# A change to a kernel

A Trainium2 kernel in raw Bass for eight cores. Each change is traced through the code before it is run; then its result is given, and at the end why.

## The inputs

From the reference program:

~~~python
kernel_name = 'mk_sandwich_d2_jaxref_r8_2bdd86'
~~~

The reference program's inputs, by name, type and shape, before any split over the cores:

~~~text
L0_attn_x: float32 [8, 512, 128]
L0_attn_Wq: float32 [128, 128]
L0_attn_gq: float32 [128]
L0_attn_bq: float32 [128]
L0_attn_Wk: float32 [128, 128]
L0_attn_gk: float32 [128]
L0_attn_bk: float32 [128]
L0_attn_Wv: float32 [128, 128]
L0_attn_gv: float32 [128]
L0_attn_bv: float32 [128]
L0_attn_Wp: float32 [128, 128]
L0_attn_bp: float32 [128]
L0_ffn_gate_w: float32 [16, 128]
L0_ffn_w1: float32 [16, 64, 128]
L0_ffn_w2: float32 [16, 128, 64]
L0_ffn_sfc1: float32 [256, 128]
L0_ffn_sfc2: float32 [256, 128]
L0_ffn_sfc3: float32 [128, 256]
L1_attn_W_Q: float32 [128, 128]
L1_attn_W_K: float32 [128, 128]
L1_attn_W_V: float32 [128, 128]
L1_attn_W_K_prime: float32 [128, 128]
L1_attn_W_O: float32 [128, 128]
L1_attn_alpha: float32 []
L1_ffn_wqkv: float32 [2, 128, 1536]
L1_ffn_q_scale: float32 [2, 64]
L1_ffn_k_scale: float32 [2, 64]
L1_ffn_wo: float32 [2, 512, 128]
L1_ffn_ln_g: float32 [2, 128]
L1_ffn_ln_b: float32 [2, 128]
L1_ffn_w1: float32 [2, 128, 682]
L1_ffn_b1: float32 [2, 682]
L1_ffn_w2: float32 [2, 341, 128]
L1_ffn_b2: float32 [2, 128]
~~~

## The kernel

This version passes the check below. Parts that the changes do not touch are left out, as marked.

~~~python
from contextlib import ExitStack
import numpy as np
import concourse.bass as bass
from concourse import mybir
ALU = mybir.AluOpType
ACT = mybir.ActivationFunctionType
AX = mybir.AxisListType
F32 = mybir.dt.float32
F32R = mybir.dt.float32r
BF16 = mybir.dt.bfloat16
U32 = mybir.dt.uint32
P = 128
B, N, D = 8, 512, 128
T = N // P
TILES = B * T
REST = TILES - T
CHUNKS = 4
CHUNK = REST // CHUNKS
EPS = 1e-5
NEG = -1e30
EXPERTS, HID_E, SHARED = 16, 64, 256
UNITS = SHARED // P + EXPERTS * HID_E // P
HEADS, HD = 16, 8
G = HEADS // 4
LAYERS, LH, LD = 2, 8, 64
INNER = LH * LD
PAIRS = LH // 2
BACK = 64
HID_F = 341
FF = [(0, 128), (128, 128), (256, HID_F - 256)]
def build(nc, x, wl0, gb, bp, gate, ew_a, ew_u, ew_d, wl1, alpha, wqkv, qks, wo, lngb, fw1, fb1, fw2, fb2,
          c_mat, c_sel, c_band, c_small, c_rot, c_place, out):
    ctx = ExitStack()
    with ctx:
        def sb(name, shape, dt=F32):
            return ctx.enter_context(nc.sbuf_tensor(name, shape, dt))
        def signal(name):
            return ctx.enter_context(nc.semaphore(name))
        ps = ctx.enter_context(nc.psum_tensor("ps", [P, 8, 512], F32))
        arena = ctx.enter_context(nc.sbuf_tensor("arena", [P, 8192], F32))
        arena2 = ctx.enter_context(nc.sbuf_tensor("arena2", [P, TILES * (D + 1)], F32))
        def part(start, *dims, arena=arena):
            names = "abcdef"[:len(dims)]
            size = int(np.prod(dims))
            flat = arena[:, start:start + size]
            if len(dims) == 1:
                return flat
            return flat.rearrange(f"p ({' '.join(names)}) -> p {' '.join(names)}", **dict(zip(names, dims)))
# ... lines 49 to 76 left out
        ident_r = sb("ident_r", [P, P], F32R)
# ... lines 78 to 129 left out
        q_max = sb("q_max", [P, G, N], F32R)
# ... lines 131 to 133 left out
        mx = sb("mx", [P, 2, T, P], F32R)
# ... lines 135 to 215 left out
        s_vps = signal("s_vps")
        s_vaug = signal("s_vaug")
        s_proj = signal("s_proj")
        s_ones = signal("s_ones")
# ... lines 220 to 224 left out
        s_aps = signal("s_aps")
        s_amax = signal("s_amax")
        s_mps = signal("s_mps")
        s_shift = signal("s_shift")
        s_sps = signal("s_sps")
        s_exp = signal("s_exp")
        s_pv = signal("s_pv")
        s_oT = signal("s_oT")
        s_ops = signal("s_ops")
        s_onrm = signal("s_onrm")
        s_att = signal("s_att")
        s_lout = signal("s_lout")
# ... lines 237 to 266 left out
        f_down = signal("f_down")
        s_final = signal("s_final")
        s_out = signal("s_out")
        out_rows = out.rearrange("(t p) d -> p t d", p=P)
        FIRST_LOADS = [(mats[:], c_mat), (w0[:], wl0)]
        LOADS = {
            "norm": [(gb_sb[:], gb), (bp_sb[:], bp)],
            "moe": [(gate_sb[:], gate), (sel_f, c_sel), (wa_sb[:], ew_a), (wu_sb[:], ew_u), (wd_sb[:], ew_d)],
            "staged": [(band_f, c_band), (rot_in, c_rot), (qks_sb[:], qks), (place_in, c_place),
                       (alpha_sb[:, 0:1], alpha)],
            "heads": [(w1_sb[:], wl1)],
            "local": [(wqkv_sb[:], wqkv), (wo_sb[:], wo),
                      (lngb_sb[:], lngb), (fw1_sb[:], fw1), (fb1_sb[:], fb1), (fw2_sb[:], fw2), (fb2_sb[:], fb2)],
        }
        FIRST_LOADED = 16 * len(FIRST_LOADS)
        LOADED = {use: 16 * len(loads) for use, loads in LOADS.items()}
        block = ctx.enter_context(nc.Block())
        STEPS = 2 * G
        STEP = 8
        EXP_AFTER = STEP + 2
        EXPS = STEP * STEPS
        BODIES = EXPS + EXP_AFTER + 6
        ALL_FIVE = -(-2 * (EXPS - EXP_AFTER) // 3) * 3
        def exp_bank(m):
            return m % 3 if m < ALL_FIVE else (m - ALL_FIVE) % 5
        KINDS = (1, 0, 2)
        TERMS = ((0, 0, 1), (0, 1, 0), (0, 1, 0))
        KIND_BANK = (0, 1, 1)
        SPREAD = 16 * 3
        TILE = 8
        AT = dict(project_k=-19, project_q=-16, project_v=-12, turn_k=-8, turn_q=-8, mask=-7, scores=-6, probs0=2,
                  probs1=4, weigh=7, output=8,
                  squares_k=-14, squares_q=-13, values=-2, copy_k=-5, copy_q=-4, exps0=-1, exps1=1, copy_probs0=6,
                  copy_probs1=6, heads=9,
                  rotate_k=-17, sums=-15, rotate_q=-14, scale_k=-13, max0=-6, max1=-2, sum0=-1, sum1=1, added=7,
                  norm_k=-15, rows_q=-14, norm_q=-12, norm0=-3, norm1=-2)
        HALF_AT = dict(turn_rows=(-20, -4), shift=(16, 43), turn_normed=(25, 51), up0=(26, 54), up1=(30, 56),
                       up2=(32, 57), down0=(36, 59), down1=(44, 63), down2=(45, 63),
                       copy_rows=(-21, 1), copy_normed=(27, 49), gelu0=(30, 57), gelu1=(39, 60), gelu2=(43, 62),
                       moments=(18, 36), normed=(20, 44), hid0=(26, 53), hid1=(28, 54), hid2=(35, 56),
                       bias=(34, 51), rows=(37, 62), last_moments=(52, 63), last_normed=(52, 66), last_added=(57, 79),
                       rstd=(18, 38), last_rstd=(61, 79))
        LAYER_SLOTS = 67
        FIRST, LAST = -21, 80
        H2 = N // 2
        sum_bank, up_bank = (0, 7), (1, 3)
        def timetable():
            return [(l, s - l * LAYER_SLOTS) for s in range(FIRST, (LAYERS - 1) * LAYER_SLOTS + LAST)
                    for l in range(LAYERS) if FIRST <= s - l * LAYER_SLOTS < LAST]
        def tile_at(n, op):
            t, r = divmod(n - AT[op], TILE)
            return t if r == 0 and 0 <= t < T else None
        def half_at(n, op):
            return HALF_AT[op].index(n) if n in HALF_AT[op] else None
        def half_no(l, t, e):
            return 2 * (l * T + t) + e + 1
        def half_norm_no(l, h):
            return 5 + 2 * l + h
        def last_norm_no(h):
            return 5 + 2 * LAYERS + h
        def turn_no(l, what, h):
            if what:
                return 5 + 4 * l + (2 if l + 1 < LAYERS else 1) * h
            return 3 + h if l == 0 else 2 + 4 * l + 2 * h
        def tiles_before(k):
            return T * (k - 1) if k <= 2 else 2 * T + 2 * (k - 3)
        def chunk_no(l, h, c):
            return 6 * l + 3 * h + c
        @block.sync
        def _(sp):
            def store_out():
                for h in range(2):
                    half = slice(2 * h, 2 * h + 2)
                    sp.wait_ge(s_final, h + 1)
                    sp.dma_start(out_rows[:, half, :], xc[:, half, :]).then_inc(s_out, 16)
            sp.dma_start(x_in[:, :, :], x[:, 0:T, :]).then_inc(p_own, 16)
            for c in range(CHUNKS):
# ... lines 344 to 348 left out
            def spread(g, kind):
                dst = q_max[:, g, :] if kind == 0 else kk[:, g, kind - 1, :]
                for r in range(3):
                    src = (near, left)[TERMS[kind][r]]
                    sp.dma_start(dst[r:P:4, :].bitcast(F32), src[32 * g:32 * g + 32, kind, :].bitcast(F32))\
                        .then_inc(s_spread[g][kind], 16)
# ... lines 355 to 370 left out
        def _(pool):
# ... lines 372 to 396 left out
            pool.wait_ge(s_disp, 1)
            pool.memset(mx[:, :, :, :].bitcast(F32), 0.0)
            pool.tensor_copy(ident_r[:, :], ident)
            pool.tensor_copy(place[:, :, :], place_in[:, :, :])
# ... lines 401 to 409 left out
            def rstd(k, m=T):
                dst = ln_rs2 if k in (2, 4) else ln_rs
                pool.wait_ge(s_var, k)
                pool.tensor_tensor(dst[:, 0:m], ln_ve[:, 0:m], half_neg[:, 0:m], ALU.pow).then_inc(s_rstd, 1)
# ... lines 414 to 419 left out
            rstd(2)
            pool.wait_ge(s_amax, 16)
            pool.tensor_copy(band[:, :, :], band_f[:, :, :])
            H = LD // 2
# ... lines 424 to 433 left out
            for g in range(G - 1):
                pool.wait_ge(s_onrm, 2 * g + 2)
                first, second = (o_nrm[:, i, :, :].rearrange("p (t j) d -> p t (j d)", t=T) for i in range(2))
                pool.tensor_tensor(att[:, :, 32 * g:32 * g + 32], first, second, ALU.add).then_inc(s_att, 1)
            rstd(3)
            rstd(4)
            def inverse_norms(l, t, c):
                pool.wait_ge(l_ss, l * T + t + 1)
                pool.tensor_tensor(rn[:, t, c, :], ssq[:, c, :], half_neg[:, 0:LH], ALU.pow)\
                    .then_inc((l_rnq, l_rnk)[c], 1)
            def q_rows(l, t):
                i = l * T + t + 1
                pool.wait_ge(l_qprod, i)
                if i >= 2:
                    pool.wait_ge(l_qps, i - 1)
                pool.tensor_tensor(qk_rows[:, 0, :], rq[:, 0, :], rq[:, 1, :], ALU.add).then_inc(l_qrow, 1)
            def norm_probs(l, t, e):
                pool.wait_ge(l_r, half_no(l, t, e))
                pool.tensor_tensor(l_p[:, e:LH:2, :], l_p[:, e:LH:2, :],
                                   l_rec[:, e:LH:2].unsqueeze(2).to_broadcast([P, PAIRS, P]), ALU.mult)\
                    .then_inc(l_pn, 1)
            for l, n in timetable():
# ... lines 456 to 473 left out
                h = half_at(n, "last_rstd")
                if h is not None and l == LAYERS - 1:
                    rstd(last_norm_no(h), 2)
        @block.scalar
        def _(act):
# ... lines 479 to 501 left out
            def columns(k, dst):
                act.wait_ge(s_turned, k)
                act.copy(dst, ps[:, 0, :]).then_inc(s_cols, 1)
# ... lines 505 to 518 left out
            def rounded(kind):
                act.wait_ge(s_proj, KINDS.index(kind) + 1)
                act.copy(near[:, kind, :], ps[:, KIND_BANK[kind], :]).then_inc(s_near, 1)
            def shifts(s):
                act.wait_ge(s_mps, s + 1)
                act.copy(q_exp[:, s % 2, :], ps[:, 7, :]).then_inc(s_shift, 1)
            def weighed(s):
                act.wait_ge(s_pv, 8 * (s + 1))
                if s >= 1:
                    act.wait_ge(s_ops, s)
                act.copy(oT[:, :], ps[:, 6, :]).then_inc(s_oT, 1)
            def exps(e, done=None):
                w, jp = divmod(e, 2)
                if jp == 0 and w >= 3:
                    act.wait_ge(s_pv, 2 * (w - 2))
                for i in range(2):
                    m = 2 * e + i
                    if i == 1 and done is not None:
                        weighed(done)
                    act.wait_ge(s_sps, m + 1)
                    act.activation(prob[:, w % 3, 2 * jp + i, :], ps[:, exp_bank(m), :], ACT.Exp,
                                   scale=HD ** -0.5).then_inc(s_exp, 1)
            def placed(i):
                act.wait_ge(s_placed, i + 1)
                dst = (kk[:, 0, 0, :], q_max[:, 0, :])[i]
                act.activation(dst, ps[:, (2, 6)[i], :], ACT.Identity, bias=(k_ones[:, 0:1], 0.0)[i]).then_inc(s_first, 1)
            rounded(KINDS[0])
            rounded(KINDS[1])
            act.wait_ge(s_ones, 1)
            placed(0)
            placed(1)
            rounded(KINDS[2])
            act.activation(scratch[:, :], zero, ACT.Exp)
            act.wait_ge(s_vone, 1)
            act.wait_ge(s_vps, 1)
            act.copy(v_aug[:, :, :, 0:HD], ps[:, 7, :].rearrange("p (t h d) -> p t h d", t=T, d=HD))\
                .then_inc(s_vaug, 1)
            for k in range(BODIES):
                e, s, r = k - EXP_AFTER, k // STEP - 1, k % STEP
                done = s - 1 if r == 4 and s >= 1 else None
                if 0 <= e < EXPS:
                    exps(e, done)
                elif done is not None:
                    weighed(done)
                if r == 0 and 0 <= s < STEPS:
                    shifts(s)
            columns(2, xT[:, :])
            act.wait_ge(s_zero, 1)
            act.wait_ge(s_w["local"], LOADED["local"])
            def columns_late(l, h):
                act.wait_ge(s_turned, turn_no(l, 0, h))
                act.copy(hT[0:64, H2 * h:H2 * h + H2], ps[0:64, sum_bank[h], H2:N])
                w = H2 - h
                act.copy(hT[64:P, H2 * h + 1:H2 * h + 1 + w], ps[64:P, sum_bank[h], H2:H2 + w])\
                    .then_inc(s_cols, 1)
            def normed_columns(l, h):
                act.wait_ge(s_turned, turn_no(l, 1, h))
                act.activation(xT[:, H2 * h:H2 * h + H2], ps[:, sum_bank[h], 0:H2], ACT.Identity,
                               bias=lngb_sb[:, l, 1:2], scale=lngb_sb[:, l, 0:1]).then_inc(s_cols, 1)
            def gelu(l, h, c):
                i, m = chunk_no(l, h, c), FF[c][1]
                act.wait_ge(f_up, i + 1)
                if i >= 2:
                    act.wait_ge(f_hid, i - 1)
                act.activation(act_h[0:m, i % 2, 0:H2], ps[0:m, up_bank[h] + c % 2, 0:H2], ACT.Gelu,
                               bias=fb1_sb[0:m, l, 1, c:c + 1]).then_inc(f_act, 1)
            def squares(l, t, c):
                i = l * T + t + 1
                if i >= 2:
                    act.wait_ge(l_ss, i - 1)
                act.wait_ge(l_qkv, 3 * (i - 1) + (2, 1)[c])
                act.activation(sq[:, c, :], ps[:, c, :], ACT.Square).then_inc(l_sq, 1)
            def values(l, t):
                i = l * T + t + 1
                act.wait_ge(l_qkv, 3 * i)
                act.copy(v_loc[:, t, :], ps[:, 2, :]).then_inc(l_v, 1)
            def turned_k(l, t):
                act.wait_ge(l_kps, l * T + t + 1)
                windows = kT[:, :, t * P:(t + 2) * P].rearrange("p a (b c) -> p a b c", c=64)
                act.copy(windows[:, :, 0:4:3, :], ps[:, 5, :].rearrange("p (a w c) -> p a w c", a=PAIRS, c=64))\
                    .then_inc(l_kT, 1)
            def turned_q(l, t):
                act.wait_ge(l_qps, l * T + t + 1)
                act.copy(qT[:, t % 2, :, :].rearrange("p a n -> p (a n)"), ps[:, 6, :]).then_inc(l_qT, 1)
            def turned_probs(l, t, e):
                act.wait_ge(l_pps, half_no(l, t, e))
                if t >= 1:
                    act.wait_ge(l_pv, l * T + t)
                act.copy(l_pT[:, e, :, :].rearrange("p a n -> p (a n)"), ps[:, 5 + e, :]).then_inc(l_pT_in, 1)
            def exps(l, t, e):
                act.wait_ge(l_max, half_no(l, t, e))
                if t >= 1:
                    act.wait_ge(l_pps, half_no(l, t - 1, e))
                for a in range(PAIRS):
                    h = 2 * a + e
                    last = act.activation(l_p[:, h, :], ps[:, 3 + e, a * P:(a + 1) * P], ACT.Exp,
                                          bias=l_nb[:, h:h + 1], scale=l_sc[:, t % 2, h:h + 1])
                last.then_inc(l_exp, 1)
            def heads_out(l, t):
                act.wait_ge(l_pv, l * T + t + 1)
                act.copy(l_oT[:, :, :].rearrange("p a n -> p (a n)"), ps[:, 7, :]).then_inc(l_o, 1)
            columns_late(0, 0)
            columns_late(0, 1)
            for l, n in timetable():
# ... lines 623 to 628 left out
                h = half_at(n, "copy_rows")
                if h is not None and l >= 1:
                    columns_late(l, h)
                t = tile_at(n, "copy_probs0")
# ... lines 633 to 660 left out
                for c in range(len(FF)):
                    h = half_at(n, f"gelu{c}")
                    if h is not None:
                        gelu(l, h, c)
                        if c == len(FF) - 1 and h == 1 and l + 1 < LAYERS:
                            act.activation(scratch[:, :], zero, ACT.Exp)
        @block.vector
        def _(dve):
            H = LD // 2
            def in_banks(first, second):
                return [ps[:, (first, second)[t // 2], t % 2 * P:(t % 2 + 1) * P] for t in range(T)]
            def moments(src, var, ready=None, count=0):
                for t in range(T):
                    if ready is not None and t % 2 == 0:
                        dve.wait_ge(ready, count + t // 2 + 1)
                    dve.bn_stats(ln_st[:, t, :], src[t])
                dve.drain()
                for t in range(T):
                    dve.bn_aggr(ln_mv[:, t, :], ln_st[:, t, :])
                dve.drain()
                dve.tensor_scalar(ln_ve[:, :], ln_mv[:, :, 1], EPS, None, ALU.add).then_inc(var, 1)
            def normed(src, dst, rows=None):
                for t in range(T):
                    tile = dve.tensor_scalar(dst[:, t, :], src[:, t, :], ln_mv[:, t, 0:1], ln_rs2[:, t:t + 1],
                                             ALU.subtract, ALU.mult)
                    if rows:
                        tile.then_inc(rows, 1)
                dve.drain()
            def residual_norm(k, src, ready, count, x_old, shifted, x_new, dst, var, rstd, rows):
                moments(src, var, ready, count)
                for t in range(T):
                    dve.scalar_tensor_tensor(shifted[:, t, :], src[t], ln_mv[:, t, 0:1], x_old[:, t, :],
                                             ALU.subtract, ALU.mult, accum_out=ln_cov[:, t:t + 1])
                dve.drain()
                dve.tensor_scalar(ln_cov[:, :], ln_cov[:, :], 2.0 / D, None, ALU.mult)
                dve.drain()
                dve.wait_ge(rstd, k)
                dve.scalar_tensor_tensor(ln_ve[:, :], ln_rs[:, :], -EPS, ln_cov[:, :], ALU.mult, ALU.add)
                dve.drain()
                dve.tensor_tensor(ln_ve[:, :], ln_ve[:, :], ln_rs[:, :], ALU.mult)
                dve.drain()
                dve.tensor_tensor(ln_ve[:, :], ln_ve[:, :], x_vk[:, :], ALU.add).then_inc(var, 1)
                for t in range(T):
                    dve.scalar_tensor_tensor(shifted[:, t, :], src[t], ln_rs[:, t:t + 1], x_old[:, t, :],
                                             ALU.mult, ALU.add)
                dve.tensor_tensor(ln_nm[:, :], ln_mv[:, :, 0], ln_rs[:, :], ALU.mult)
                dve.drain()
                dve.tensor_tensor(ln_mv[:, :, 0], ln_nm[:, :], x_mu[:, :], ALU.add)
                dve.drain()
                dve.wait_ge(rstd, k + 1)
                normed(shifted, dst, rows)
                for t in range(T):
                    dve.tensor_scalar(x_new[:, t, :], shifted[:, t, :], ln_nm[:, t:t + 1], None, ALU.subtract)
                dve.tensor_scalar(x_vk[:, :], ln_ve[:, :], 1.0, None, ALU.add)
                dve.drain()
# ... lines 716 to 720 left out
            def rest_stats(c):
                r = slice(c * CHUNK, (c + 1) * CHUNK)
                dve.wait_ge(p_rest[c], 16)
                for t in range(c * CHUNK, (c + 1) * CHUNK):
                    dve.bn_stats(r_st[:, t, :], x_rest[:, t, :])
                dve.drain()
                for t in range(c * CHUNK, (c + 1) * CHUNK):
                    dve.bn_aggr(r_mv[:, t, :], r_st[:, t, :])
                dve.drain()
                dve.tensor_scalar(r_ve[:, r], r_mv[:, r, 1], EPS, None, ALU.add).then_inc(p_var, 1)
# ... lines 731 to 764 left out
            def rows_ready(tiles):
                dve.drain().then_inc(s_rows, tiles)
# ... lines 767 to 784 left out
            def unit(n):
                dve.wait_ge(s_silu, n + 1)
                if n >= 2:
                    dve.wait_ge(s_down, n - 1)
                dve.tensor_tensor(hid[:, n % 2, :], ps[:, 3 + n % 2, :], act_h[:, n % 2, :], ALU.mult)\
                    .then_inc(s_hid, 1)
# ... lines 791 to 796 left out
            E = EXPERTS
# ... lines 798 to 809 left out
            def remainder(kind):
                dve.wait_ge(s_near, KINDS.index(kind) + 1)
                dve.tensor_tensor(left[:, kind, :], ps[:, KIND_BANK[kind], :], near[:, kind, :].bitcast(F32), ALU.subtract)\
                    .then_inc(s_left, 1)
            def maxima(n):
                s, qt, j = n // 16, n // 4 % 4, n % 4
                if s >= 2 and n % 16 == 0:
                    dve.wait_ge(s_mps, s - 1)
                dve.wait_ge(s_aps, n + 1)
                c = 32 * j + 3 + 4 * (s % 2)
                dve.tensor_reduce(mx[:, s % 2, qt, c:c + 1], ps[:, 3 + n % 3, :], AX.X, ALU.max,
                                  negate=True).then_inc(s_amax, 1)
            def output(s):
                g, a = divmod(s, 2)
                dve.wait_ge(s_ops, s + 1)
                if s >= 2 and a == 0:
                    dve.wait_ge(s_att, g)
                o = ps[:, 7, :].rearrange("p (u c) -> p u c", c=32)
                dve.reciprocal(rec[:, :], o[:, :, HD])
                dve.drain()
                dve.scalar_tensor_tensor(o_nrm[:, a, :, :], o[:, :, 0:HD], alpha_sb[:, a:a + 1],
                                         rec[:, :].unsqueeze(2).to_broadcast([P, T * 4, HD]), ALU.mult, ALU.mult)\
                    .then_inc(s_onrm, 1)
                if a == 1 and g == G - 1:
                    dve.drain()
                    first, second = (o_nrm[:, i, :, :].rearrange("p (t j) d -> p t (j d)", t=T) for i in range(2))
                    dve.tensor_tensor(att[:, :, 32 * g:32 * g + 32], first, second, ALU.add)
            dve.wait_ge(c_heads, 1)
            remainder(KINDS[0])
            remainder(KINDS[1])
            for k in range(BODIES):
                s, r = k // STEP - 1, k % STEP
                if k == 1:
                    remainder(KINDS[2])
                if k < EXPS:
                    maxima(2 * k)
                    maxima(2 * k + 1)
                if r == 7 and s >= 1:
                    output(s - 1)
            dve.wait_ge(s_att, G - 1)
            rows_ready(T)
            residual_norm(3, in_banks(1, 3), s_lout, 0, xb, o_rows, xc, y, s_var, s_rstd, s_rows)
            def half_moments(l, h):
                dve.wait_ge(l_shps, 2 * l + h + 1)
                for i in range(2):
                    dve.bn_stats(half_st[:, i, 0, :], rows_of[l][:, 2 * h + i, 0:64])
                    dve.bn_stats(half_st[:, i, 1, :], ps[:, up_bank[h], 64 * i:64 * i + 64])
                dve.drain()
                for i in range(2):
                    dve.bn_aggr(ln_mv[:, i, :], half_st[:, i, :, :].rearrange("p a s -> p (a s)"))
                dve.drain()
                dve.tensor_scalar(ln_ve[:, 0:2], ln_mv[:, 0:2, 1], EPS, None, ALU.add).then_inc(s_var, 1)
            def half_normed(l, h):
                dve.wait_ge(s_rstd, half_norm_no(l, h))
                for i in range(2):
                    for dst, src in ((xn[:, 2 * h + i, 0:64], rows_of[l][:, 2 * h + i, 0:64]),
                                     (xn[:, 2 * h + i, 64:P], ps[:, up_bank[h], 64 * i:64 * i + 64])):
                        last = dve.tensor_scalar(dst, src, ln_mv[:, i, 0:1], ln_rs[:, i:i + 1],
                                                 ALU.subtract, ALU.mult)
                    last.then_inc(s_rows, 1)
                dve.drain()
            def hidden(l, h, c):
                i, m = chunk_no(l, h, c), FF[c][1]
                dve.wait_ge(f_act, i + 1)
                if i >= 2:
                    dve.wait_ge(f_down, i - 1)
                dve.scalar_tensor_tensor(hid[0:m, i % 2, 0:H2], ps[0:m, up_bank[h] + c % 2, H2:N],
                                         fb1_sb[0:m, l, 0, c:c + 1], act_h[0:m, i % 2, 0:H2],
                                         ALU.add, ALU.mult).then_inc(f_hid, 1)
            def bias_added(l, h):
                src, dst = (v[:, 2 * h:2 * h + 2, :] for v in (rows_of[l], rows_of[l + 1]))
                dve.tensor_tensor(dst, src, fb2_sb[:, l, :].unsqueeze(1).to_broadcast([P, 2, D]), ALU.add)
            def ff_rows(l, h):
                dst = rows_of[l + 1][:, 2 * h:2 * h + 2, :]
                dve.drain()
                dve.wait_ge(f_down, chunk_no(l, h, 2) + 1)
                dve.tensor_tensor(dst, dst, ps[:, sum_bank[h], 0:H2].rearrange("p (t d) -> p t d", t=2), ALU.add)
                if l + 1 < LAYERS:
                    rows_ready(2)
                else:
                    dve.drain()
            def sums(l, t):
                i = l * T + t + 1
                dve.wait_ge(l_sq, 2 * i)
                if i >= 2:
                    dve.wait_ge(l_rnq, i - 1)
                dve.tensor_reduce(ssq[:, :, :], sq[:, :, :].rearrange("p i (h d) -> p i h d", d=LD), AX.X, ALU.add)
                dve.drain()
                dve.tensor_scalar(ssq[:, :, :], ssq[:, :, :], 1e-24, None, ALU.max).then_inc(l_ss, 1)
            def rotated(l, t, c):
                i = l * T + t + 1
                dve.wait_ge(l_sq, 2 * i - c)
                if i >= 2:
                    dve.wait_ge((l_qrow, l_krow)[c], i - 1)
                pa, pb = (rq[:, i, :].rearrange("p (h d) -> p h d", d=LD) for i in range(2)) if c == 0 else (ra, rb)
                src = ps[:, c, :].rearrange("p (h d) -> p h d", d=LD)
                cos = rot[:, l, 2 * c, t, :].unsqueeze(1).to_broadcast([P, LH, LD])
# ... lines 907 to 911 left out
                if c == 0:
                    last.then_inc(l_qprod, 1)
                else:
                    dve.drain()
                    dve.tensor_tensor(ra[:, :, :], ra[:, :, :], rb[:, :, :], ALU.add).then_inc(l_kread, 1)
            def scaled_k(l, t):
                i = l * T + t + 1
                dve.wait_ge(l_rnk, i)
                if i >= 2:
                    dve.wait_ge(l_kps, i - 1)
                dve.tensor_tensor(qk_rows[:, 1, :].rearrange("p (h d) -> p h d", d=LD), ra[:, :, :],
                                  rn[:, t, 1, :].unsqueeze(2).to_broadcast([P, LH, LD]), ALU.mult)\
                    .then_inc(l_krow, 1)
            def local_scale(l, t):
                dve.wait_ge(l_rnq, l * T + t + 1)
                dve.tensor_scalar(l_sc[:, t % 2, :], rn[:, t, 0, :], 8.0, None, ALU.mult)
            def local_max(l, t, e):
                r = slice(e, LH, 2)
                dve.wait_ge(l_s, half_no(l, t, e))
                dve.tensor_reduce(l_mx[:, r], ps[:, 3 + e, :].rearrange("p (a c) -> p a c", a=PAIRS), AX.X, ALU.max,
                                  negate=True)
                dve.drain()
                dve.tensor_tensor(l_nb[:, r], l_mx[:, r], l_sc[:, t % 2, r], ALU.mult).then_inc(l_max, 1)
            def reciprocals(l, t, e):
                r = slice(e, LH, 2)
                dve.wait_ge(l_exp, half_no(l, t, e))
                dve.tensor_reduce(l_sum[:, r], l_p[:, r, :], AX.X, ALU.add)
                dve.drain()
                dve.reciprocal(l_rec[:, r], l_sum[:, r]).then_inc(l_r, 1)
            def last_moments(h):
                for i in range(2):
                    dve.bn_stats(ln_st[:, i, :], y[:, 2 * h + i, :])
                dve.drain()
                for i in range(2):
                    dve.bn_aggr(ln_mv[:, i, :], ln_st[:, i, :])
                dve.drain()
                dve.tensor_scalar(ln_ve[:, 0:2], ln_mv[:, 0:2, 1], EPS, None, ALU.add).then_inc(s_var, 1)
            def last_normed(h):
                dve.wait_ge(s_rstd, last_norm_no(h))
                for i in range(2):
                    dve.tensor_scalar(xn[:, 2 * h + i, :], y[:, 2 * h + i, :], ln_mv[:, i, 0:1],
                                      ln_rs[:, i:i + 1], ALU.subtract, ALU.mult)
                dve.drain()
            def last_added(h):
                half = slice(2 * h, 2 * h + 2)
                dve.tensor_tensor(xc[:, half, :], xc[:, half, :], xn[:, half, :], ALU.add).then_inc(s_final, 1)
            def output_added(l, t):
                dve.wait_ge(l_wo, l * T + t + 1)
                dve.tensor_tensor(rows_of[l][:, t, :], rows_of[l][:, t, :], ps[:, 7, 0:D], ALU.add)\
                    .then_inc(l_res, 1)
# ... lines 962 to 1020 left out
        def _(pe):
            def turn(src, dst, rows=None, count=0):
                for t in range(T):
                    if rows:
                        pe.wait_ge(rows, count + (t + 1))
                    last = pe.transpose(dst[:, t * P:(t + 1) * P], src[:, t, :], ident)
                return last
            def stir(bank, times):
                for _ in range(times):
                    pe.matmul(ps[:, bank, :], calm[:, 0:P], calm[:, :], start=True, stop=True)
            pe.wait_ge(s_w0, FIRST_LOADED)
            pe.wait_ge(p_one, 1)
            def gram(i):
                last = pe.matmul(ps[:, 4, 0:D + 1], xn_all[:, i, 0:D], xn_all[:, i, :],
                                 start=(i == 0), stop=(i == TILES - 1))
                return last
# ... lines 1037 to 1048 left out
            last.then_inc(p_gram, 1)
            stir(0, 1)
            pe.wait_ge(p_cov, 1)
            for i in range(3):
                pe.matmul(ps[:, 6, i:i + 1], w0[:, i, :], cov[:, D:D + 1], start=True, stop=True)
            pe.matmul(ps[:, 5, 0:3 * D], cov[:, 0:D], w0[:, 0:3, :].rearrange("p i d -> p (i d)"),
                      start=True, stop=True).then_inc(p_wcov, 1)
            stir(0, 2)
            pe.wait_ge(p_prod, 1)
            for i in range(3):
                last = pe.matmul(ps[:, 7, i:i + 1], wcov[:, i, :], one, start=True, stop=True)
            last.then_inc(p_diag, 1)
            stir(0, 16)
            pe.wait_ge(s_sig, 1)
            for t in range(T):
                last = pe.transpose(ps[:, 3, t * P:(t + 1) * P], sig[:, 2, t * P:(t + 1) * P], ident)
            last.then_inc(a_turned, 1)
            stir(0, 3)
            pe.wait_ge(a_cols, 1)
            for t in range(T):
# ... lines 1069 to 1071 left out
            for bank in (3, 5):
                pe.matmul(ps[:, bank, 0:2 * P], ident, bp_sb[:, :].unsqueeze(1).to_broadcast([P, 2, D]),
                          start=True, stop=False, skip_group_check=True)
            pe.wait_ge(s_vv, 1)
            pe.matmul(ps[:, 4, P:2 * P], vv[:, :], w0[:, 3, :], start=True, stop=True).then_inc(s_vvwps, 1)
            stir(0, 1)
            pe.wait_ge(s_vvw, 1)
            pe.wait_ge(s_qk, 1)
            for t in range(T):
                last = pe.matmul(ps[:, (3, 5)[t // 2], t % 2 * P:(t % 2 + 1) * P], sig[:, 0, t * P:(t + 1) * P],
                                 vvw[:, :], start=False, stop=True, skip_group_check=True)
                if t % 2 == 1:
                    last.then_inc(s_oput, 1)
            def turn_rows(k, src):
                turn(src, ps[:, 0, :], s_rows, tiles_before(k)).then_inc(s_turned, 1)
            stir(0, 10)
            pe.wait_ge(a_var, 1)
            stir(0, 10)
            pe.wait_ge(a_var, 2)
            stir(0, 5)
            turn(xn, ps[:, 0, :], a_rows).then_inc(a_turned, 1)
            stir(7, 2)
            pe.wait_ge(a_cols, 2)
            pe.wait_ge(s_w["moe"], LOADED["moe"])
# ... lines 1096 to 1100 left out
            def down(n):
                pe.wait_ge(s_hid, n + 1)
                for t in range(T):
                    last = pe.matmul(ps[:, (7, 6)[t // 2], t % 2 * P:(t % 2 + 1) * P],
                                     hid[:, n % 2, t * P:(t + 1) * P], wd_sb[:, n, :],
                                     start=(n == 0 and t % 2 == 0), stop=(n == UNITS - 1), skip_group_check=True)
                    if t == T - 1 or n == UNITS - 1 and t % 2 == 1:
                        last.then_inc(s_down, 1)
            for n in range(UNITS):
# ... lines 1110 to 1118 left out
                if n < 2:
                    last = pe.matmul(ps[:, 3 + n % 2, :], wu_sb[:, n, :], xT[:, :], start=True, stop=True)
                else:
                    if n == 2:
                        pe.wait_ge(s_dispT, 1)
# ... lines 1124 to 1127 left out
            down(UNITS - 1)
            stir(0, 8)
            pe.wait_ge(s_var, 1)
            stir(0, 10)
            pe.wait_ge(s_var, 2)
            stir(0, 5)
            turn_rows(1, xn)
            stir(5, 3)
            pe.wait_ge(s_cols, 1)
            pe.wait_ge(c_heads, 1)
            pe.wait_ge(s_w["heads"], LOADED["heads"])
            def project_heads(kind):
                pe.matmul(ps[:, KIND_BANK[kind], :], w1_sb[:, kind, :], xT[:, :], start=True, stop=True).then_inc(s_proj, 1)
            def scores_for_maxima(n):
                s, qt, j = n // 16, n // 4 % 4, n % 4
                g, a = divmod(s, 2)
                r = slice(32 * j, 32 * j + 32)
                if n % 16 == 0:
                    if g == 0:
                        pe.wait_ge(s_first, 2)
                    else:
                        pe.wait_ge(s_spread[g][0], SPREAD)
                    if g or a:
                        pe.wait_ge(s_spread[g][1 + a], SPREAD)
                if n >= 3:
                    pe.wait_ge(s_amax, n - 2)
                pe.matmul(ps[:, 3 + n % 3, :], q_max[r, g, qt * P:(qt + 1) * P], kk[r, g, a, :],
                          start=True, stop=True).then_inc(s_aps, 1)
            def turn_maxima(s):
                g, a = divmod(s, 2)
                stir(7, 2)
                pe.matmul(ps[:, 7, :], ident_r[:, :], q_max[:, g, :], start=True, stop=False, skip_group_check=True)
                pe.wait_ge(s_amax, 16 * (s + 1))
                for qt in range(T):
                    last = pe.matmul(ps[:, 7, qt * P:(qt + 1) * P], mx[:, a, qt, :], ident_r[:, :],
                                     start=False, stop=True, skip_group_check=True)
                last.then_inc(s_mps, 1)
            def scores_for_exps(m):
                w, j = divmod(m, 4)
                s, kt = divmod(w, 4)
                g, a = divmod(s, 2)
                if m % 16 == 0:
                    pe.wait_ge(s_shift, s + 1)
                if 3 <= m < ALL_FIVE + 3:
                    pe.wait_ge(s_exp, m - 2)
                elif m >= ALL_FIVE + 5:
                    pe.wait_ge(s_exp, m - 4)
                r = slice(32 * j, 32 * j + 32)
                pe.matmul(ps[:, exp_bank(m), :], kk[r, g, a, kt * P:(kt + 1) * P], q_exp[r, a, :],
                          start=True, stop=True).then_inc(s_sps, 1)
            def weigh(w, h):
                s, kt = divmod(w, 4)
                half = slice(h * (N // 2), (h + 1) * (N // 2))
                pe.wait_ge(s_exp, 4 * w + 4)
                if kt == 0 and h == 0 and s >= 1:
                    pe.wait_ge(s_oT, s)
                for j in range(4):
                    last = pe.matmul(ps[32 * j:32 * j + 32, 6, half], v_aug[:, kt, 4 * (s // 2) + j, :],
                                     prob[:, w % 3, j, half], start=(kt == 0 and h == 0), stop=(kt == T - 1),
                                     skip_group_check=True)
                last.then_inc(s_pv, 1)
            def turn_output(s):
                pe.wait_ge(s_oT, s + 1)
                for t in range(T):
                    last = pe.transpose(ps[:, 7, t * P:(t + 1) * P], oT[:, t * P:(t + 1) * P], ident)
                last.then_inc(s_ops, 1)
            def project_values():
                for t in range(T):
                    last = pe.matmul(ps[:, 7, t * P:(t + 1) * P], xT[:, t * P:(t + 1) * P], w1_sb[:, 3, :],
                                     start=True, stop=True)
                last.then_inc(s_vps, 1)
            def place_first(i):
                kind, bank = KINDS[i], (2, 6)[i]
                pe.wait_ge(s_near, i + 1)
                pe.matmul(ps[:, bank, :], place[:, 2 * i, :], near[:, kind, :], start=True, stop=False)
                pe.wait_ge(s_left, i + 1)
                pe.matmul(ps[:, bank, :], place[:, 2 * i + 1, :], left[:, kind, :], start=False, stop=True)\
                    .then_inc(s_placed, 1)
            project_heads(KINDS[0])
            project_heads(KINDS[1])
            stir(6, 1)
            place_first(0)
            stir(6, 2)
            place_first(1)
            stir(7, 3)
            free = (s_vaug, 1)
            for k in range(BODIES):
                e, s, r = k - EXP_AFTER, k // STEP - 1, k % STEP
                for i in range(2):
                    if k < EXPS:
                        scores_for_maxima(2 * k + i)
                    if 0 <= e < EXPS:
                        scores_for_exps(2 * e + i)
                if k == 0:
                    project_heads(KINDS[2])
                if k == 1:
                    project_values()
                if e < 3:
                    stir(6, 3)
                if k > EXPS and e < EXPS:
                    stir(5, 2)
                if 3 <= e < EXPS + 3:
                    weigh((e - 3) // 2, (e - 3) % 2)
                if r == 0 and 0 <= s < STEPS:
                    pe.wait_ge(*free)
                    turn_maxima(s)
                    free = (s_shift, s + 1)
                if r == 7 and s >= 1:
                    pe.wait_ge(*free)
                    turn_output(s - 1)
                    free = (s_onrm, s)
            stir(2, 5)
            turn_rows(2, att)
            stir(2, 2)
            pe.wait_ge(s_cols, 2)
            for t in range(T):
                last = pe.matmul(ps[:, (1, 3)[t // 2], t % 2 * P:(t % 2 + 1) * P], xT[:, t * P:(t + 1) * P],
                                 w1_sb[:, 4, :], start=True, stop=True)
                if t % 2 == 1:
                    last.then_inc(s_lout, 1)
            stir(2, 6)
            pe.wait_ge(s_var, 3)
            stir(2, 10)
            pe.wait_ge(s_var, 4)
            stir(2, 5)
            def turn_half(l, what, h):
                k = turn_no(l, what, h)
                src = (rows_of[l], xn)[what]
                for i in range(2):
                    pe.wait_ge(s_rows, tiles_before(k) + i + 1)
                    o = H2 * (1 - what) + P * i
                    last = pe.transpose(ps[:, sum_bank[h], o:o + P], src[:, 2 * h + i, :], ident)
                last.then_inc(s_turned, 1)
            def project(l, t, c):
                i = l * T + t + 1
                if i >= 2:
                    pe.wait_ge((l_qprod, l_kread, l_v)[c], i - 1)
                pe.matmul(ps[:, c, :], hT[:, t * P:(t + 1) * P], wqkv_sb[:, l, c, :],
                          start=True, stop=True).then_inc(l_qkv, 1)
            def turn_q_or_k(l, t, c):
                i = l * T + t + 1
                rows, turned = ((l_qrow, l_qps), (l_krow, l_kps))[c]
                pe.wait_ge(rows, i)
                for a in range(PAIRS):
                    last = pe.transpose(ps[:, 6 - c, a * P:(a + 1) * P], qk_rows[:, c, a * P:(a + 1) * P], ident)
                last.then_inc(turned, 1)
            def local_masks(l, t):
                if l or t:
                    pe.wait_ge(l_exp, 2 * (l * T + t))
                if l and not t:
                    pe.wait_ge(f_hid, chunk_no(l - 1, 1, 2) + 1)
                masked = band[:, 0 if t else 1, :].unsqueeze(1).to_broadcast([P, PAIRS, P])
                for e in range(2):
                    pe.matmul(ps[:, 3 + e, :].rearrange("p (a c) -> p a c", a=PAIRS), ident_bf[:, :], masked,
                              start=True, stop=False, skip_group_check=True)
            def local_scores(l, t):
                pe.wait_ge(l_qT, l * T + t + 1)
                pe.wait_ge(l_kT, l * T + t + 1)
                windows = kT[:, :, t * P:(t + 2) * P].rearrange("p a (b c) -> p a b c", c=64)
                for a in range(PAIRS):
                    for w in range(2):
                        for e in range(2):
                            d, q = slice(64 * e, 64 * e + 64), slice(64 * w, 64 * w + 64)
                            last = pe.matmul(ps[q, 3 + e, a * P:(a + 1) * P].rearrange("p (b c) -> p b c", c=64),
                                             qT[d, t % 2, a, q], windows[d, a, 0:2, :] if w == 0 else windows[d, a, 0:4:3, :],
                                             start=False, stop=(a == PAIRS - 1), skip_group_check=True)
                            if a == PAIRS - 1 and w == 1:
                                last.then_inc(l_s, 1)
            def turn_probs(l, t, e):
                if t + 1 < T:
                    pe.wait_ge((l_kT, l_qT)[e], l * T + t + 2)
                if e == 0:
                    stir(5, 1)
                pe.wait_ge(l_pn, half_no(l, t, e))
                for a in range(PAIRS):
                    last = pe.transpose(ps[:, 5 + e, a * P:(a + 1) * P], l_p[:, 2 * a + e, :], ident)
                last.then_inc(l_pps, 1)
            def local_weigh(l, t):
                pe.wait_ge(l_pT_in, half_no(l, t, 1))
                pe.wait_ge(l_mix[t], 16 * (2 if t else 1) * (l + 1))
                if t >= 1:
                    pe.wait_ge(l_res, l * T + t)
                for a in range(PAIRS):
                    for w in range(2):
                        for e in range(2):
                            h, q = 2 * a + e, slice(64 * w, 64 * w + 64)
                            last = pe.matmul(ps[64 * e:64 * e + 64, 7, a * P + 64 * w:a * P + 64 * w + 64],
                                             (v_mix, v_loc)[w][:, t, h * LD:(h + 1) * LD], l_pT[:, e, a, q],
                                             start=(a == 0 and w == 0), stop=(a == PAIRS - 1 and w == 1),
                                             skip_group_check=True)
                last.then_inc(l_pv, 1)
            def output_rows(l, t):
                pe.wait_ge(l_o, l * T + t + 1)
                for a in range(PAIRS):
                    last = pe.matmul(ps[:, 7, 0:D], l_oT[:, a, :], wo_sb[:, l, a, :],
                                     start=(a == 0), stop=(a == PAIRS - 1))
                last.then_inc(l_wo, 1)
            def shift_upper(l, h):
                pe.wait_ge(l_res, l * T + 2 * h + 2)
                up, v = up_bank[h], rows_of[l]
                pe.matmul(ps[:, up, 0:P].rearrange("p (t d) -> p t d", t=2), shift, v[:, 2 * h:2 * h + 2, 64:P],
                          start=True, stop=False)
                if h == 0:
                    last = pe.matmul(ps[:, up, 64:P], carry, v[:, 0, 64:P], start=False, stop=True)
                else:
                    last = pe.matmul(ps[:, up, 0:P].rearrange("p (t d) -> p t d", t=2), carry, v[:, 1:3, 64:P],
                                     start=False, stop=True)
                last.then_inc(l_shps, 1)
            def ff_up(l, h, c):
                o, m = FF[c]
                if c == 0:
                    pe.wait_ge(s_cols, turn_no(l, 1, h))
                if c >= 2:
                    pe.wait_ge(f_hid, chunk_no(l, h, c) - 1)
                for a in range(2):
                    w = (1 - a) * HID_F + o
                    last = pe.matmul(ps[0:m, up_bank[h] + c % 2, H2 * a:H2 * a + H2], fw1_sb[:, l, w:w + m],
                                     xT[:, H2 * h:H2 * h + H2], start=True, stop=True)
                last.then_inc(f_up, 1)
            def ff_down(l, h, c):
                i, m = chunk_no(l, h, c), FF[c][1]
                pe.wait_ge(f_hid, i + 1)
                for t in range(2):
                    last = pe.matmul(ps[:, sum_bank[h], t * P:(t + 1) * P], hid[0:m, i % 2, t * P:(t + 1) * P],
                                     fw2_sb[0:m, l, c, :], start=(c == 0 and t == 0), stop=(c == 2),
                                     skip_group_check=True)
                last.then_inc(f_down, 1)
# ... lines 1355 to 1383 left out
                t = tile_at(n, "output")
# ... lines 1385 to 1420 left out
    half = np.arange(0, LD, 2, dtype=np.float32)
# ... lines 1422 to 1462 left out
def kernel(**inputs):
# ... lines 1464 to 1467 left out
    def cat(parts, axis=1):
        return np.concatenate(parts, axis=axis)
    def rows(v, shape):
        return np.broadcast_to(v, shape)
# ... lines 1472 to 1504 left out
    args = [nc.dram_tensor(k, a.shape, mybir.dt.from_np(a.dtype), kind="ExternalInput").ap()
            for k, a in cores[0].items()]
    args.append(nc.dram_tensor("out", (N, D), F32, kind="ExternalOutput").ap())
# ... lines 1508 to 1511 left out
~~~

## The check

Each version is built for the chip and then run in the instruction-level simulator with its race detector on. The run must end, and the outputs must be finite and agree with the reference within bounds. A version can fail by a data race, a semaphore race, a deadlock, NaN or inf, wrong values, a read of memory that it has not written, or a refusal by the build. The simulator fills memory that was never written with NaN and refuses most reads of bytes that still belong to an earlier tile. The race detector takes semaphore waits and drains, with what follows from them, as order. Queue order serves between TensorE's matmuls and transposes, except in the row-tile case below; on another engine it does not order a compute instruction's write after an earlier compute instruction's read, whatever the distance. It also counts as data races, when nothing orders them, two engines on one PSUM bank and 32-partition quadrant, reads included; two matmuls from different row tiles of one tiling mode into one bank and quadrant; and two Pool instructions in which different Q7 cores both read or both write the same 16 partitions, the cores being counted from each operand's start partition. A wait on an engine's compute instruction covers its earlier compute instructions. Most reads of SBUF or PSUM bytes last written under another tensor's name are refused, padding included.

## Change 1, to the kernel above

~~~diff
--- before.py
+++ after.py
@@ -285,7 +285,7 @@
         STEP = 8
         EXP_AFTER = STEP + 2
         EXPS = STEP * STEPS
-        BODIES = EXPS + EXP_AFTER + 6
+        BODIES = EXPS + EXP_AFTER + 11
         ALL_FIVE = -(-2 * (EXPS - EXP_AFTER) // 3) * 3
         def exp_bank(m):
             return m % 3 if m < ALL_FIVE else (m - ALL_FIVE) % 5
@@ -555,7 +555,7 @@
                 .then_inc(s_vaug, 1)
             for k in range(BODIES):
                 e, s, r = k - EXP_AFTER, k // STEP - 1, k % STEP
-                done = s - 1 if r == 4 and s >= 1 else None
+                done = s - 1 if r == 4 and 1 <= s <= STEPS else None
                 if 0 <= e < EXPS:
                     exps(e, done)
                 elif done is not None:
@@ -843,9 +843,10 @@
                     remainder(KINDS[2])
                 if k < EXPS:
                     maxima(2 * k)
+                if r == 4 and s >= 2:
+                    output(s - 2)
+                if k < EXPS:
                     maxima(2 * k + 1)
-                if r == 7 and s >= 1:
-                    output(s - 1)
             dve.wait_ge(s_att, G - 1)
             rows_ready(T)
             residual_norm(3, in_banks(1, 3), s_lout, 0, xb, o_rows, xc, y, s_var, s_rstd, s_rows)
@@ -1153,15 +1154,21 @@
                     pe.wait_ge(s_amax, n - 2)
                 pe.matmul(ps[:, 3 + n % 3, :], q_max[r, g, qt * P:(qt + 1) * P], kk[r, g, a, :],
                           start=True, stop=True).then_inc(s_aps, 1)
-            def turn_maxima(s):
-                g, a = divmod(s, 2)
-                stir(7, 2)
-                pe.matmul(ps[:, 7, :], ident_r[:, :], q_max[:, g, :], start=True, stop=False, skip_group_check=True)
-                pe.wait_ge(s_amax, 16 * (s + 1))
-                for qt in range(T):
-                    last = pe.matmul(ps[:, 7, qt * P:(qt + 1) * P], mx[:, a, qt, :], ident_r[:, :],
-                                     start=False, stop=True, skip_group_check=True)
-                last.then_inc(s_mps, 1)
+            def queries_put(s):
+                if s >= 3:
+                    pe.wait_ge(s_onrm, s - 2)
+                elif s >= 1:
+                    pe.wait_ge(s_shift, s)
+                else:
+                    pe.wait_ge(s_vaug, 1)
+                pe.matmul(ps[:, 7, :], ident_r[:, :], q_max[:, s // 2, :], start=True, stop=False,
+                          skip_group_check=True)
+            def turn_maxima(s, qt):
+                pe.wait_ge(s_amax, 16 * s + 4 * (qt + 1))
+                last = pe.matmul(ps[:, 7, qt * P:(qt + 1) * P], mx[:, s % 2, qt, :], ident_r[:, :],
+                                 start=False, stop=True, skip_group_check=True)
+                if qt == T - 1:
+                    last.then_inc(s_mps, 1)
             def scores_for_exps(m):
                 w, j = divmod(m, 4)
                 s, kt = divmod(w, 4)
@@ -1186,11 +1193,16 @@
                                      prob[:, w % 3, j, half], start=(kt == 0 and h == 0), stop=(kt == T - 1),
                                      skip_group_check=True)
                 last.then_inc(s_pv, 1)
-            def turn_output(s):
-                pe.wait_ge(s_oT, s + 1)
-                for t in range(T):
+            def turn_output(s, half):
+                if half == 0:
+                    pe.wait_ge(s_oT, s + 1)
+                    pe.wait_ge(s_shift, min(s + 3, STEPS))
+                    if s >= 1:
+                        pe.wait_ge(s_onrm, s)
+                for t in (2 * half, 2 * half + 1):
                     last = pe.transpose(ps[:, 7, t * P:(t + 1) * P], oT[:, t * P:(t + 1) * P], ident)
-                last.then_inc(s_ops, 1)
+                if half == 1:
+                    last.then_inc(s_ops, 1)
             def project_values():
                 for t in range(T):
                     last = pe.matmul(ps[:, 7, t * P:(t + 1) * P], xT[:, t * P:(t + 1) * P], w1_sb[:, 3, :],
@@ -1210,7 +1222,6 @@
             stir(6, 2)
             place_first(1)
             stir(7, 3)
-            free = (s_vaug, 1)
             for k in range(BODIES):
                 e, s, r = k - EXP_AFTER, k // STEP - 1, k % STEP
                 for i in range(2):
@@ -1228,14 +1239,15 @@
                     stir(5, 2)
                 if 3 <= e < EXPS + 3:
                     weigh((e - 3) // 2, (e - 3) % 2)
+                if r in (2, 3) and s >= 2:
+                    turn_output(s - 2, r - 2)
+                if r == 6 and s + 1 < STEPS:
+                    queries_put(s + 1)
+                if r == 7 and s + 1 < STEPS:
+                    for qt in range(T - 1):
+                        turn_maxima(s + 1, qt)
                 if r == 0 and 0 <= s < STEPS:
-                    pe.wait_ge(*free)
-                    turn_maxima(s)
-                    free = (s_shift, s + 1)
-                if r == 7 and s >= 1:
-                    pe.wait_ge(*free)
-                    turn_output(s - 1)
-                    free = (s_onrm, s)
+                    turn_maxima(s, T - 1)
             stir(2, 5)
             turn_rows(2, att)
             stir(2, 2)
~~~

### Trace

1. Hunks in order.
 - `BODIES` goes from 80 to 85 (64+10+6 to 64+10+11).
 - ACT: `done` is limited to `1 <= s <= STEPS`.
 - DVE: `output` moves from r=7 (argument s-1) to r=4 (argument s-2), between the two `maxima`; it touches bank 7, `rec`, `o_nrm`.
 - PE: `turn_maxima` splits into `queries_put` (bank 7, `q_max`, `ident_r`) and a per-qt `turn_maxima` (`mx`, s_amax, s_mps); `stir(7, 2)` goes.
 - PE: `turn_output` becomes two halves with its own waits on s_oT, s_shift, s_onrm.
 - PE: `free` is removed, and the loop tail is rescheduled.

2. Trip counts, with STEPS=8 and s = k//8-1. `turn_output(s - 2, r - 2)` first runs at k=26,27 (s=2, output 0), in general at k=8j+26 and 8j+27, and for j=7 at k=82,83. DVE `output(j)` runs at k=8j+28, so output 7 is at k=84, the last body of 85. ACT `weighed(j)` runs at k=8j+20, the last at k=76. The new body k=84 has s=9, r=4; without the bound it would call `weighed(8)`, and `1 <= s <= STEPS` stops that. Every output is made once.

3. `queries_put(p)` runs at k=8p+6, from k=6 (s=-1, s+1=0) to k=62. `turn_maxima(p, 0..2)` runs at k=8p+7 and `turn_maxima(p, 3)` at k=8p+8, so p=7 ends at k=64. s_mps gets one increment per p, at qt=3. `shifts(p)` sits at ACT k=8p+8 and waits s_mps p+1. The counts agree.

4. Is `mx` complete when each qt block is read? `maxima(n)` writes block `n // 4 % 4` and brings s_amax to n+1. `pe.wait_ge(s_amax, 16 * s + 4 * (qt + 1))` for s=0, qt=0 is 4, covering n=0..3; for s=3, qt=2 it is 60, covering n=56..59. DVE may still write qt+1, which is a different slice. Reuse of the half by step s+2 waits s_mps s+1, raised after the qt=3 read. Closed both ways.

5. Is `q_max[:, s // 2, :]` present at `queries_put`? `scores_for_maxima(16s)` at k=8s waits s_first 2 or the spread semaphores on the same PE queue, six bodies earlier. Closed.

6. Bank 7 ownership, first trips. `project_values` writes it at k=1, and ACT copies it and raises s_vaug. `queries_put(0)` at k=6 waits s_vaug 1. That wait also stands before the first `weigh` at k=13, which reads `v_aug`, so removing `free` loses nothing there. `queries_put(1)` at k=14 waits s_shift 1 and `queries_put(2)` at k=22 waits s_shift 2, so ACT has finished reading each time. `turn_output(0)` at k=26 waits s_shift min(3,8)=3, after `shifts(2)`. DVE reads only after s_ops 1. `queries_put(3)` at k=30 waits s_onrm 1, that is output 0.

7. Middle and last trips. `turn_output(3)` at k=50 waits s_shift 6 and s_onrm 3; `queries_put(6)` at k=54 waits s_onrm 4. Does that order ACT as well, since s>=3 drops the s_shift wait? `turn_output(s-3)` came before it on PE and waited s_shift s, which is `shifts(s-1)`. `turn_output(5)` at k=66 waits s_shift 8; outputs 6 and 7 at k=74 and 82 wait s_onrm 6 and 7. `shifts(s)` and a DVE read of bank 7 cannot meet either, because s_mps s+1 follows `queries_put(s)`, which waited s_onrm. No bank conflict.

8. Accumulation in bank 7. `queries_put` has start=True over all 512 columns; the four `turn_maxima` matmuls have start=False. By the Trainium skill's PSUM page a start matmul clears the has_written bits of the whole bank on the 32-partition quadrants it writes, so could one fall between k=8p+6 and 8p+8? `turn_output` is at 8p+2 and 8p+3; the loop's stirs use banks 6 and 5; `project_values` is at k=1. None falls between, so the sums are the same as before.

9. The two halves of `turn_output` write columns 0:256 and 256:512; s_ops rises only after the second. `oT` is rewritten by `weighed(s+1)`, which waits s_ops s+1. Closed.

10. DVE against itself: `reciprocal` overwrites `rec`, read by the previous output's scalar_tensor_tensor. What orders this? `output(s)` waits s_ops s+1; `turn_output(s)` waited `s_onrm, s`, raised by that earlier instruction. The same chain orders `o_nrm` rewrites on DVE, and Pool's reads are covered by `s_att, g` at a=0. The drain between `rec`'s write and read remains.

11. `turn_maxima(7, 3)` also guards banks 3 to 5: at k=65 `stir(5, 2)` and m=111 (bank 3) follow `maxima` 125 and 126. ALL_FIVE is 108. At k=64 the wait is 16*7+16=128, before k=65 on the PE queue; k=64 itself uses m=108,109, banks 0 and 1. Closed.

12. Deadlock, by body index.
 - DVE `output(j)` at 8j+28 needs PE body 8j+27. To get there PE needs s_amax at most n-2=16j+53 for n=16j+55, and DVE has passed that.
 - `turn_output(j)` needs `weighed(j)` at ACT 8j+20, `shifts(j+2)` at ACT 8j+24 and `output(j-1)` at DVE 8j+20. All are earlier.
 - `weighed(s)` at 8s+20 needs s_ops s from PE 8s+19, and PE's next `weigh(4(s+1), 0)` at 8s+21 needs s_oT s+1. Earlier again.
 - `queries_put(p)` at 8p+6 needs `output(p-3)` at DVE 8p+4, which comes before `maxima(16p+9)`, after scores already issued.
 - `output(2)` at k=44 waits s_att 1, for which Pool needs s_onrm 2 from `output(1)` at k=36. Pool lines 424 to 433 are left out, but the diff does not alter them.
 No cycle appears.

13. `q_exp`: `shifts(s)` at ACT 8s+8 overwrites what scores of step s-2 read; ACT's exps at 8s+1 already waited the last s_sps of that step. After the loop, `turn_rows(2, att)` waits s_rows, raised after `output(7)` and a drain, and Pool's third att is covered by `s_att, G - 1`.

14. Operands are the former ones resliced: fp32r matmuls into one bank, fp32 transposes. Nothing new in legality or space.

15. Nothing found fails. The riskiest new access is `queries_put(s)` overwriting bank 7 right after DVE's `output(s-3)`; `pe.wait_ge(s_onrm, s - 2)` closes it, with `pe.wait_ge(s_shift, min(s + 3, STEPS))` closing ACT's side. The forecast is a pass.

Verdict before the run: it passes the check (chance of passing: 92 in 100).

### Result

The version passed the check. It also gave the right result on a Trainium2 chip.

## Why change 1 passed

A near version failed with a data race:

~~~text
PsumBankConflict: PSUM bank conflict (core 0): PE WRITE(ps) and the earlier DVE READ(ps) both use PSUM bank 7, partitions 0-31, and nothing orders them: the earlier instruction is DVE instruction #330 and engine PE is only synchronized with DVE instructions through #328.
[cut]
~~~

From that version to this one:

~~~diff
--- before.py
+++ after.py
@@ -1198,4 +1198,6 @@
                     pe.wait_ge(s_oT, s + 1)
                     pe.wait_ge(s_shift, min(s + 3, STEPS))
+                    if s >= 1:
+                        pe.wait_ge(s_onrm, s)
                 for t in (2 * half, 2 * half + 1):
                     last = pe.transpose(ps[:, 7, t * P:(t + 1) * P], oT[:, t * P:(t + 1) * P], ident)
~~~

The tightest place is bank 7 in the tail of the loop. `turn_output(s)` overwrites columns that DVE's `output(s-1)` reads with its `reciprocal` and `scalar_tensor_tensor`, and may still be reading unless a wait orders the two.

For s = 1 to 5 the preceding `queries_put(s+2)` already carries the order, since its `pe.wait_ge(s_onrm, s - 2)` becomes a wait for s_onrm s. The last call is `queries_put(7)` at k=62, which waits only for s_onrm 5. At k=74 and k=82, `turn_output(6)` and `turn_output(7)` have no such predecessor. `s_oT` and `s_shift` come from ACT and do not cover DVE's `output(5)` and `output(6)`, which follow the last `maxima` (k=63). PE's s_amax wait for 128 therefore does not reach them.

The line that holds is `pe.wait_ge(s_onrm, s)` under `if s >= 1:`. The near version lacks exactly these two lines. Its message reports a PE write of bank 7 against an earlier DVE read, with PE synchronized only through #328 while the read is #330. The pair is likely `turn_output(6)` and a read in `output(5)`.

The deciding rule is the check's: two engines on one bank and quadrant need an order. The PSUM page also calls such an overlap a collision. In the old kernel `free = (s_onrm, s)` gave this order.

The trace in hindsight. The forecast was right. Step 7 decided it, noting that outputs 6 and 7 "wait s_onrm 6 and 7"; step 10 used the same wait for `rec`. One reason in step 7 is false for early trips: "queries_put(s), which waited s_onrm" holds only for s = 3 to 7. For s = 0 it waits s_vaug 1, and for s = 1 and 2 it waits s_shift. There the first DVE output read is held back by `turn_output(0)`, which waits s_shift 3. Step 15 named `queries_put(s)` as the riskiest access, while the near run broke where no `queries_put` runs between DVE's read and the next transpose. Step 12 rested partly on Pool's left-out lines; the pass settles that no deadlock occurs.

To carry over. When a shared wait such as `free` is split among several writers of one PSUM bank in a pipelined loop, check the last trips, where a neighbouring call that carried the order has stopped running.
